# A change to a kernel

A Trainium2 kernel in Tile for eight cores. Each change is traced through the code before it is run; then its result is given, and at the end why.

## The inputs

From the reference program:

~~~python
kernel_name = 'mk_seq_preln_d1_jaxref_r8_078685'
_drawn_inputs = setup_float32
def setup_float32(seed: int=0):
    np.random.seed(seed)
    _w = jnp.asarray
    def _L0_attn_setup():
        import jax, jax.numpy as jnp
        import numpy as np
        E = 128
        H = 16
        D = E // H
        WIN = 32
        STRIDE = 128
        G = 1
        B = 2
        L = 4097
        key = jax.random.key(0)
        ks = jax.random.split(key, 9)
        s = 0.02
        return {'hidden_states': jax.random.normal(ks[0], (B, L, E), jnp.float32), 'Wq': jax.random.normal(ks[1], (E, E), jnp.float32) * s, 'bq': jnp.zeros((E,), jnp.float32), 'Wk': jax.random.normal(ks[2], (E, E), jnp.float32) * s, 'bk': jnp.zeros((E,), jnp.float32), 'Wv': jax.random.normal(ks[3], (E, E), jnp.float32) * s, 'bv': jnp.zeros((E,), jnp.float32), 'Wo': jax.random.normal(ks[4], (E, E), jnp.float32) * s, 'bo': jnp.zeros((E,), jnp.float32)}
    _L0_attn_in = _L0_attn_setup()
    def _L0_ffn_setup():
        import jax, jax.numpy as jnp
        import numpy as np
        NUM_EXPERTS = 8
        TOP_K = 2
        key = jax.random.key(0)
        ks = jax.random.split(key, 5)
        B, L, E, H, N = (2, 256, 128, 256, NUM_EXPERTS)
        return {'x': jax.random.normal(ks[0], (B, L, E), dtype=jnp.float32), 'gate_kernel': jax.random.normal(ks[1], (E, N), dtype=jnp.float32) / np.sqrt(E), 'w0_kernel': jax.random.normal(ks[2], (N, E, H), dtype=jnp.float32) / np.sqrt(E), 'w1_kernel': jax.random.normal(ks[3], (N, E, H), dtype=jnp.float32) / np.sqrt(E), 'wo_kernel': jax.random.normal(ks[4], (N, H, E), dtype=jnp.float32) / np.sqrt(H)}
    _L0_ffn_in = _L0_ffn_setup()
    _d = {'L0_attn_hidden_states': _L0_attn_in['hidden_states'], 'L0_attn_Wq': _L0_attn_in['Wq'], 'L0_attn_bq': _L0_attn_in['bq'], 'L0_attn_Wk': _L0_attn_in['Wk'], 'L0_attn_bk': _L0_attn_in['bk'], 'L0_attn_Wv': _L0_attn_in['Wv'], 'L0_attn_bv': _L0_attn_in['bv'], 'L0_attn_Wo': _L0_attn_in['Wo'], 'L0_attn_bo': _L0_attn_in['bo'], 'L0_ffn_gate_kernel': _L0_ffn_in['gate_kernel'], 'L0_ffn_w0_kernel': _L0_ffn_in['w0_kernel'], 'L0_ffn_w1_kernel': _L0_ffn_in['w1_kernel'], 'L0_ffn_wo_kernel': _L0_ffn_in['wo_kernel']}
    _x0 = _d['L0_attn_hidden_states']
    _d['L0_attn_hidden_states'] = jax.random.normal(jax.random.fold_in(jax.random.key(0), 1), (32, 256, 128), dtype=_x0.dtype)
    del _x0
    return _d
def setup_float32(seed=0):
    import zlib
    import numpy as np
    out = dict(_drawn_inputs(seed))
    spreads = {'L0_attn_bq': (0.0, 0.8),
     'L0_attn_bk': (0.0, 0.8),
     'L0_attn_bv': (0.0, 0.317),
     'L0_attn_bo': (0.0, 0.1)}
    factors = {'L0_attn_Wq': 8.0, 'L0_attn_Wk': 8.0, 'L0_attn_Wv': 3.586}
    for name, (base, spread) in spreads.items():
        noise = np.random.default_rng([zlib.crc32(name.encode()), seed]).standard_normal(out[name].shape)
        drawn = base * np.exp(spread * noise) if base else spread * noise
        out[name] = jnp.asarray(drawn.astype(out[name].dtype))
    for name, factor in factors.items():
        out[name] = (out[name] * factor).astype(out[name].dtype)
    return out
def setup_inputs():
    return {k: jnp.asarray(v).astype(jnp.bfloat16) for k, v in setup_float32(0).items()}
~~~

## The kernel

This version passes the check below. Lines that stand in the diff are not repeated here, as marked.

~~~python
from concourse import mybir
import concourse.bass as bass
F32 = mybir.dt.float32
BF16 = mybir.dt.bfloat16
I32 = mybir.dt.int32
OP = mybir.AluOpType
AF = mybir.ActivationFunctionType
AX = mybir.AxisListType
P = 128
E = 128
NH = 16
NEXP = 8
EPS = 1e-5
PRE = "L0_attn_"
# ... lines 15 to 22 stand in the diff
    return [
        (0, 0, 32, 33),
        (1, 0, 16, 97),
        (1, 64, 16, 161),
        (3, 0, 16, 1),
        (3, 64, 16, 129),
        (2, 0, 31, 193),
    ]
def kernel(tc, ins, outs):
    nc = tc.nc
    out = outs[0]
    x = ins[PRE + "hidden_states"]
    from contextlib import ExitStack
    with ExitStack() as st:
        cp = st.enter_context(tc.sbuf_pool(name="const", bufs=1))
        wk = st.enter_context(tc.sbuf_pool(name="work", bufs=2))
        ap_ = st.enter_context(tc.sbuf_pool(name="apool", bufs=10))
        mp = st.enter_context(tc.sbuf_pool(name="mpool", bufs=5))
        xp = st.enter_context(tc.sbuf_pool(name="xpool", bufs=3))
        ph = st.enter_context(tc.psum_pool(name="ph", bufs=2))
        pu = st.enter_context(tc.psum_pool(name="pu", bufs=2))
        pb = st.enter_context(tc.psum_pool(name="pb", bufs=1))
        st.enter_context(tc.manual_schedule(engines={nc.tensor.engine, nc.vector.engine, nc.scalar.engine,
                                                     nc.gpsimd.engine}))
        xs = cp.tile([P, 8, E], BF16, name="xs")
        xn = cp.tile([P, 4, 2 * E], BF16, name="xn")
        bo_b = cp.tile([P, E], BF16, name="bo_b")
        G = cp.tile([E, NEXP], BF16, name="G")
        w0 = cp.tile([E, NEXP, 256], BF16, name="w0")
        w1 = cp.tile([E, NEXP, 256], BF16, name="w1")
        wo = cp.tile([P, NEXP, 2, E], BF16, name="wo")
        w0d = ins[FFN + "w0_kernel"][:, :, :].rearrange("n e h -> e n h")
        w1d = ins[FFN + "w1_kernel"][:, :, :].rearrange("n e h -> e n h")
        wod = ins[FFN + "wo_kernel"][:, :, :].rearrange("n (c h) e -> h n c e", c=2)
        W = {k: cp.tile([E, E], BF16, name=k) for k in ("Wq", "Wk", "Wv", "Wo")}
        B = {k: cp.tile([E, 1], BF16, name=k) for k in ("bq", "bk", "bv")}
        warm = cp.tile([P, 512], BF16, name="warm")
        nc.vector.memset(warm[:].bitcast(F32), 0.0)
        def load_x(eng, i):
            T, p0, n, t0 = _pieces()[i]
            eng.dma_start(out=xs[p0:p0 + 4 * n, 2 * T:2 * T + 2, :],
                          in_=x[:, t0:t0 + 2 * n, :].rearrange("s (i j) f -> s i (j f)", j=2))
        def load_w(eng, k):
# ... lines 66 to 92 stand in the diff
        for i in range(WARM):
# ... lines 94 to 101 stand in the diff
        nc.gpsimd.memset(hm16[:], 1.0)
        nc.gpsimd.affine_select(out=hm16[:], in_=hm16[:], compare_op=OP.is_ge, fill=0.0,
# ... lines 104 to 124 stand in the diff
        nc.gpsimd.affine_select(out=hmBv, in_=hmBv, compare_op=OP.is_ge, fill=0.0,
# ... lines 126 to 142 stand in the diff
            nc.vector.reduce_sum(out=gm4[:], in_=hm16[:].rearrange("p (g h) -> p g h", g=4), axis=AX.X)
            nc.vector.tensor_scalar(out=gm4[:], in0=gm4[:], scalar1=8.0 ** -0.5, scalar2=None, op0=OP.mult)
        def bias_consts():
# ... lines 146 to 151 stand in the diff
            nc.vector.tensor_copy(out=bf["bv"][:], in_=B["bv"][:])
        def rsqrt(dst, var, n):
            v = wk.tile([P, 8], F32, name="rs_v")[:, :n]
            t = wk.tile([P, 8], F32, name="rs_t")[:, :n]
            y = wk.tile([P, 8], F32, name="rs_y")[:, :n]
            nc.vector.tensor_scalar(out=v, in0=var, scalar1=EPS, scalar2=None, op0=OP.add)
            nc.vector.tensor_scalar(out=y.bitcast(I32), in0=v.bitcast(I32), scalar1=-0.5,
                                    scalar2=1597463007.0, op0=OP.mult, op1=OP.add)
            for i in range(2):
                nc.vector.scalar_tensor_tensor(out=t, in0=y, scalar=-0.5, in1=y, op0=OP.mult, op1=OP.mult)
                nc.vector.tensor_tensor(out=t, in0=t, in1=v, op=OP.mult)
                nc.vector.scalar_tensor_tensor(out=(dst if i == 1 else y), in0=t, scalar=1.5, in1=y,
                                               op0=OP.add, op1=OP.mult)
        class Norm:
            def __init__(self, name, n):
                self.st6 = cp.tile([P, n, 6], F32, name=name + "6")
                self.mv = cp.tile([P, n, 2], F32, name=name + "m")
                self.rs = cp.tile([P, n], F32, name=name + "r")
                self.n = n
            def stats(self, idx, srcs):
                for i, src in zip(idx, srcs):
                    nc.vector.bn_stats(out=self.st6[:, i, :], in_=src)
                for i in idx:
                    nc.vector.bn_aggr(out=self.mv[:, i, :], in_=self.st6[:, i, :])
            def rsqrt(self):
                rsqrt(self.rs[:], self.mv[:, :, 1], self.n)
            def apply(self, i, src, dst):
                nc.vector.tensor_scalar(out=dst, in0=src, scalar1=self.mv[:, i, 0:1],
                                        scalar2=self.rs[:, i:i + 1], op0=OP.subtract, op1=OP.mult)
        y = [pb.tile([P, 4, E], F32, name="y0"), None]
        h2 = cp.tile([P, 8, E], BF16, name="h2")
        h2T = cp.tile([E, 8 * P], BF16, name="h2T")
        ysb = cp.tile([P, 8, E], BF16, name="ysb")
        def residual(T):
            dst = y[T // 2][:, 2 * (T % 2):2 * (T % 2) + 2, :]
            nc.tensor.matmul(dst, lhsT=ident[:], rhs=xs[:, 2 * T:2 * T + 2, :], start=(T % 2 == 0), stop=False,
                             skip_group_check=True)
            nc.tensor.matmul(dst, lhsT=mean_m[:], rhs=bo_b[:].unsqueeze(1).broadcast_to([P, 2, E]),
                             start=False, stop=False, skip_group_check=True)
        def h2_to_cols(c, half, t):
            for i in (2 * half, 2 * half + 1):
                nc.tensor.transpose(out=t[:, i, :], in_=h2[:, 4 * c + i, :], identity=ident[:])
            o = 512 * c + 256 * half
            nc.scalar.copy(out=h2T[:, o:o + 256], in_=t[:, 2 * half:2 * half + 2, :].rearrange("p a b -> p (a b)"))
        gd = [nc.dram_tensor("gates%d" % c, [NEXP, 512], BF16) for c in range(2)]
        gbc = cp.tile([P, NEXP, 512], BF16, name="gbc0"), cp.tile([P, NEXP, 512], BF16, name="gbc1")
        gT = [cp.tile([8, 512], BF16, name="gT%d" % c) for c in range(2)]
        lgt = {}
        def gate_logits(c):
            lg = lgt[c] = pu.tile([P, 4, NEXP], F32, name="u")
# ... lines 202 to 230 stand in the diff
                hi = min(lo + 2, NEXP)
                nc.sync.dma_start(out=gbc[c][:, lo:hi, :],
                                  in_=gd[c][lo:hi, :].unsqueeze(0).broadcast_to([P, hi - lo, 512]))
        xg = {}
        a_t = {}
# ... lines 236 to 248 stand in the diff
            nc.tensor.matmul(a0[:], lhsT=w0[:, e, k * P:k * P + P], rhs=h2T[:, 512 * c:512 * c + 512],
                             start=True, stop=True)
            a_t[c, u] = ap_.tile([P, 512], BF16, name="a")
            nc.scalar.activation(out=a_t[c, u][:], in_=a0[:], func=AF.Silu)
        def H1(c, u):
            e, k = divmod(u, 2)
            a1_t[c, u] = pu.tile([P, 512], F32, name="u")
            nc.tensor.matmul(a1_t[c, u][:], lhsT=w1[:, e, k * P:k * P + P], rhs=xg[c, e][:], start=True, stop=True)
        def MUL(c, u):
            m = m_t[c, u] = mp.tile([P, 512], BF16, name="mm")
            if u in OFF[c]:
                ub = mp.tile([P, 512], BF16, name="ub")
                nc.scalar.copy(out=ub[:], in_=a1_t[c, u][:])
                nc.gpsimd.tensor_tensor(out=m[:], in0=a_t[c, u][:], in1=ub[:], op=OP.mult)
            else:
                nc.vector.tensor_tensor(out=m[:], in0=a_t[c, u][:], in1=a1_t[c, u][:], op=OP.mult)
        def Y(c, u):
            e, k = divmod(u, 2)
# ... lines 267 to 296 stand in the diff
        u_g = cp.tile([P, 4, 16], BF16, name="u_g")
        ex = cp.tile([P, 2, 16, 32], BF16, name="ex")
        gex = cp.tile([64, 256], BF16, name="gex")
        gsu = cp.tile([64, 1], F32, name="gsu")
        pT = cp.tile([P, 2, 4, P], BF16, name="pT")
        cx = cp.tile([P, 8, 4, 8], BF16, name="cx")
        rsj = nx.rs[:].rearrange("p (s j) -> p j s", j=2).unsqueeze(3).broadcast_to([P, 2, 4, 16])
# ... lines 304 to 311 stand in the diff
            nc.tensor.matmul(wc[:, 1, :], lhsT=cen[:], rhs=W["Wv"][:], start=True, stop=True)
        def wkv_evac():
            nc.scalar.copy(out=wkv[:], in_=S["wc"][:])
        def qk_mm():
            qk = S["qk"] = pb.tile([P, 2, 256], F32, name="n")
# ... lines 317 to 335 stand in the diff
        def vbm(w):
            nc.vector.tensor_tensor(out=vb[:, 4 * w:4 * w + 4, :, 0:32],
# ... lines 338 to 346 stand in the diff
                                    op0=OP.add, op1=OP.mult)
            gqm = S["gqm"] = wk.tile([P, 4, 16], BF16, name="gqm")
            nc.vector.tensor_tensor(out=gqm[:], in0=gqs[:].broadcast_to([P, 4, 16]),
# ... lines 350 to 357 stand in the diff
        def up_mm():
            nc.tensor.matmul(S["gl"][:, 16:80], lhsT=wkv[:, 0, :], rhs=S["gqm"][:], start=True, stop=True)
# ... lines 360 to 366 stand in the diff
            nc.scalar.copy(out=xnT[:], in_=S["xt"][:])
        def rmax(w):
            nc.vector.reduce_max(out=nmx[w][:, :, 0], in_=S["sc%d" % w][:].rearrange("p g h k -> p (g h) k"), axis=AX.X,
                                 negate=True)
        def sub(w):
            nc.tensor.matmul(S["sc%d" % w][:].rearrange("p g h k -> p (g h) k"), lhsT=ident[:],
                             rhs=nmx[w][:].broadcast_to([P, 16, 32]), start=False, stop=True, skip_group_check=True)
        def sT_mm():
            sT = S["gl"][:, 80:208].rearrange("p (j s h) -> p j s h", j=2, s=4)
            for s in range(4):
                for j in range(2):
                    nc.tensor.matmul(sT[:, j, s, :], lhsT=xnT[:, 2 * s + j, :], rhs=u_g[:, s, :], start=True, stop=True)
        def sT_scale():
            sT = S["gl"][:, 80:208].rearrange("p (j s h) -> p j s h", j=2, s=4)
            sTr = S["sTr"] = wk.tile([P, 2, 4, 16], F32, name="sTr")
            nc.vector.tensor_tensor(out=sTr[:], in0=sT, in1=rsj, op=OP.mult)
        def gs_mm():
            gs = S["gl"][0:64, 208:464]
            for j in range(2):
                nc.tensor.matmul(gs[:, 128 * j:128 * j + 128], lhsT=S["sTr"][:, j].rearrange("p s h -> p (s h)"),
                                 rhs=identf[:], start=True, stop=True)
        def gmax():
            S["gmx"] = wk.tile([64, 1], F32, name="gmx")
            nc.vector.reduce_max(out=S["gmx"][:], in_=S["gl"][0:64, 208:464], axis=AX.X, negate=True)
        def exps():
            for w in range(2):
                nc.scalar.activation(out=ex[:, w], in_=S["sc%d" % w][:].rearrange("p g h k -> p (g h) k"), func=AF.Exp)
            nc.scalar.activation(out=gex[:], in_=S["gl"][0:64, 208:464], func=AF.Exp, bias=S["gmx"][:], accum_out=gsu[:])
        def gnorm():
            gri = wk.tile([64, 1], F32, name="gri")
            nc.vector.reciprocal(out=gri[:], in_=gsu[:])
            S["gpr"] = wk.tile([64, 256], BF16, name="gpr")
            nc.vector.tensor_scalar(out=S["gpr"][:], in0=gex[:], scalar1=gri[:], scalar2=None, op0=OP.mult)
        def ex_tr():
            tp = S["tp"] = pb.tile([P, 2, 4, P], BF16, name="m")
            for w in range(2):
                for g in range(4):
                    nc.tensor.transpose(out=tp[:, w, g, :],
                                        in_=ex[:, w, 4 * g:4 * g + 4, :].rearrange("p h k -> p (h k)"),
                                        identity=ident[:])
        def gp_tr():
            gtp = S["gtp"] = pb.tile([P, 2, 64], BF16, name="g")
            for j in range(2):
                nc.tensor.transpose(out=gtp[:, j, :], in_=S["gpr"][:, 128 * j:128 * j + 128],
                                    identity=ident[0:64, 0:64])
        def pT_evac():
            for w in range(2):
                nc.scalar.copy(out=pT[:, w], in_=S["tp"][:, w])
        def gpT_scale():
            gpT = S["gpT"] = wk.tile([P, 2, 4, 16], BF16, name="gpT")
            nc.vector.tensor_tensor(out=gpT[:], in0=S["gtp"][:].rearrange("p j (s h) -> p j s h", s=4), in1=rsj,
                                    op=OP.mult)
        def gm_mm():
            S["gl3"] = pb.tile([P, 128], F32, name="g")
            for s in range(4):
                for j in range(2):
                    nc.tensor.matmul(S["gl3"][:, 16 * s:16 * s + 16], lhsT=xnv[:, 2 * s + j, :],
                                     rhs=S["gpT"][:, j, s, :], start=(j == 0), stop=(j == 1))
        def av_mm():
            av = S["av"] = pb.tile([P, 2, 4, 36], F32, name="m")
            for w in range(2):
                for s in range(4):
                    for g in range(4):
                        nc.tensor.matmul(av[32 * s:32 * s + 32, w, g, :], lhsT=pT[:, w, g, 32 * s:32 * s + 32],
                                         rhs=vb[:, 4 * w + s, g, :], start=True, stop=True, skip_group_check=True)
        def res_b():
            y[1] = pb.tile([P, 4, E], F32, name="n")
            residual(2)
            residual(3)
        def gm_evac():
            gms = S["gms"] = wk.tile([P, 64], BF16, name="gms")
            nc.vector.tensor_copy(out=gms[:], in_=S["gl3"][:, 0:64])
        def av_norm():
            av = S["av"][:].rearrange("p w g c -> p (w g) c")
            ri = wk.tile([P, 8, 4, 1], F32, name="ri")
            nc.vector.reciprocal(out=ri[:, :, :, 0], in_=av[:, :, 32:36])
            nc.vector.tensor_tensor(out=cx[:], in0=av[:, :, 0:32].rearrange("p b (h d) -> p b h d", h=4),
                                    in1=ri[:].broadcast_to([P, 8, 4, 8]), op=OP.mult)
        def gc_mm():
            nc.tensor.matmul(S["gl3"][:, 64:128], lhsT=wkv[:, 1, :], rhs=S["gms"][:], start=True, stop=True)
        def cx_tr():
            ct = S["ct"] = pb.tile([P, 2, P], BF16, name="m")
            for w in range(2):
                nc.tensor.transpose(out=ct[:, w, :], in_=cx[:, 4 * w:4 * w + 4].rearrange("p g h d -> p (g h d)"),
                                    identity=ident[:])
        def ctx_evac():
            ctx = S["ctx"] = cp.tile([P, 2, 8, 16], BF16, name="ctx")
            nc.scalar.activation(out=ctx[:].rearrange("f j b i -> f b j i"),
                                 in_=S["ct"][:].rearrange("f w (s j i) -> f (w s) j i", s=4, j=2),
                                 func=AF.Identity, bias=bf["bv"][:])
        def gctx():
            gcm = wk.tile([P, 4, 16], F32, name="gcm")
            nc.vector.tensor_tensor(out=gcm[:], in0=S["gl3"][:, 64:128].rearrange("p (s h) -> p s h", s=4),
                                    in1=hm16[:].unsqueeze(1).broadcast_to([P, 4, 16]), op=OP.mult)
            gcs = wk.tile([P, 4], F32, name="gcs")
            nc.vector.reduce_sum(out=gcs[:], in_=gcm[:], axis=AX.X)
            nc.vector.tensor_scalar(out=ctxD[:, 124:128], in0=gcs[:], scalar1=bf["bv"][:], scalar2=None, op0=OP.add)
        def out_win():
            for j in range(2):
                nc.tensor.matmul(y[1][:, 2 + j, :], lhsT=S["ctx"][:, j].rearrange("f b i -> f (b i)"), rhs=W["Wo"][:],
                                 start=False, stop=False, skip_group_check=True)
# ... lines 468 to 500 stand in the diff
            for (t_, p0, n, t0) in _pieces():
                if t_ != T:
                    continue
                for s in range(4):
                    dst = out[:, t0:t0 + 2 * n, :].rearrange("(r s) (i j) f -> s i r (j f)", s=4, j=2)[s]
                    (nc.sync if (s % 2 == 0 or T < 2) else nc.scalar).dma_start(
                        out=dst, in_=every[p0 + s * n:p0 + (s + 1) * n, c, :, o:o + 256])
            if T == 2:
                for j in range(2):
                    dst = out[:, 255 * j, :].rearrange("(r s) f -> s r f", s=4)
                    nc.sync.dma_start(out=dst, in_=every[124:128, c, :, o + 128 * j:o + 128 * j + 128])
        def exchange(c):
            with tc.collective(replica_groups=[list(range(8))], shared_outs=[every[:, c]], sems=1) as cc:
                (recv,) = cc.sems
                inc = cc.remote_dma_broadcast_einops(
                    every[:, c], ysb[:, 4 * c:4 * c + 4, :].rearrange("p a f -> p (a f)"),
                    remote_sem=recv, repeat="R p f -> S p R f")
# ... lines 518 to 564 stand in the diff
                        H1(c, u + 1)
# ... lines 566 to 582 stand in the diff
~~~

## The check

Each version is built for the chip and then run in the instruction-level simulator with its race detector on. The run must end, and the outputs must be finite and agree with the reference within bounds. A version can fail by a data race, a semaphore race, a deadlock, NaN or inf, wrong values, a read of memory that it has not written, or a refusal by the build. The simulator fills memory that was never written with NaN and refuses most reads of bytes that still belong to an earlier tile. Tile gives a tile its slot at its first write; tiles of one tag take their slots in the order in which the code first writes them, while other ready work may be reordered; a deadlock over slots is found when the kernel is built.

## Change 1, to the kernel above

~~~diff
--- before.py
+++ after.py
@@ -15,8 +15,7 @@
 FFN = "L0_ffn_"
 NSEL = (2, 2)
 OFF = ({1, 3, 5, 7, 12, 14}, {3, 8})
-WARM = 5
-FIRST = 2
+WARM = 6
 def input_shard_spec():
     return {PRE + "hidden_states": (("core_a", "core_b", "hbm"), None, None)}
 def _pieces():
@@ -66,27 +65,26 @@
             eng.dma_start(out=W[k][:], in_=ins[PRE + k][:, :])
         def load_b(eng, k):
             eng.dma_start(out=B[k][:], in_=ins[PRE + k][:].unsqueeze(1))
+        load_x(nc.sync, 3)
+        load_x(nc.sync, 4)
         load_x(nc.sync, 0)
-        nc.gpsimd.dma_start(out=bo_b[:], in_=ins[PRE + "bo"][:].unsqueeze(0).broadcast_to([P, E]))
+        load_w(nc.scalar, "Wk")
+        load_w(nc.scalar, "Wq")
         load_x(nc.sync, 1)
-        nc.gpsimd.dma_start(out=w0[:, 0:2, :], in_=w0d[:, 0:2, :])
-        load_x(nc.scalar, 2)
-        load_x(nc.sync, 3)
-        nc.scalar.dma_start(out=G[:], in_=ins[FFN + "gate_kernel"][:, :])
-        load_x(nc.sync, 4)
-        nc.gpsimd.dma_start(out=w1[:, 0:2, :], in_=w1d[:, 0:2, :])
-        load_w(nc.scalar, "Wq")
+        load_x(nc.sync, 2)
+        load_b(nc.sync, "bk")
+        load_b(nc.sync, "bq")
         nc.sync.dma_start(out=xs[124:128, 4:6, :], in_=x[:, 0::255, :])
-        load_w(nc.scalar, "Wk")
+        nc.sync.dma_start(out=G[:], in_=ins[FFN + "gate_kernel"][:, :])
+        nc.sync.dma_start(out=xn[:], in_=x[:, :, :].rearrange("s (p j) f -> p s (j f)", j=2))
+        load_w(nc.sync, "Wv")
         load_x(nc.sync, 5)
-        nc.gpsimd.dma_start(out=w0[:, 2:5, :], in_=w0d[:, 2:5, :])
-        nc.sync.dma_start(out=xn[:], in_=x[:, :, :].rearrange("s (p j) f -> p s (j f)", j=2))
-        load_b(nc.sync, "bq")
-        load_b(nc.sync, "bk")
-        load_w(nc.sync, "Wv")
         for c in range(2):
             nc.sync.dma_start(out=wo[:, 0:4, c, :], in_=wod[:, 0:4, c, :])
         load_b(nc.sync, "bv")
+        load_w(nc.sync, "Wo")
+        for c in range(2):
+            nc.sync.dma_start(out=wo[:, 4:8, c, :], in_=wod[:, 4:8, c, :])
         dmy = cp.tile([P, 1], F32, name="dmy")
         nc.scalar.activation(out=dmy[:], in_=warm[:, 0:1], func=AF.Silu)
         wps = pb.tile([P, 512], F32, name="m")
@@ -94,8 +92,10 @@
             nc.tensor.matmul(wps[:], lhsT=warm[:, 0:P], rhs=warm[:], start=True, stop=True)
         ident = cp.tile([P, P], BF16, name="ident")
         nc.gpsimd.memset(ident[:], 0.0)
+        nc.gpsimd.dma_start(out=bo_b[:], in_=ins[PRE + "bo"][:].unsqueeze(0).broadcast_to([P, E]))
         nc.gpsimd.affine_select(out=ident[:], in_=ident[:], compare_op=OP.not_equal, fill=1.0,
                                 base=0, pattern=[[-1, P]], channel_multiplier=1)
+        nc.gpsimd.dma_start(out=w0[:, 0:2, :], in_=w0d[:, 0:2, :])
         mean_m = cp.tile([P, P], BF16, name="mean_m")
         nc.gpsimd.memset(mean_m[:], 1.0 / P)
         hm16 = cp.tile([P, NH], F32, name="hm16")
@@ -104,21 +104,17 @@
                                 base=0, pattern=[[-8, NH]], channel_multiplier=1)
         nc.gpsimd.affine_select(out=hm16[:], in_=hm16[:], compare_op=OP.is_ge, fill=0.0,
                                 base=7, pattern=[[8, NH]], channel_multiplier=-1)
-        nc.gpsimd.dma_start(out=w1[:, 2:5, :], in_=w1d[:, 2:5, :])
+        nc.gpsimd.dma_start(out=w1[:, 0:2, :], in_=w1d[:, 0:2, :])
         hid = cp.tile([P, P], BF16, name="hid")
         nc.gpsimd.memset(hid[:], 0.0)
         nc.gpsimd.affine_select(out=hid[:], in_=hid[:], compare_op=OP.not_equal, fill=0.5,
                                 base=0, pattern=[[-1, P]], channel_multiplier=1)
-        sel = cp.tile([NEXP, NEXP, P], BF16, name="sel")
-        nc.gpsimd.memset(sel[:], 1.0)
-        nc.gpsimd.affine_select(out=sel[:], in_=sel[:], compare_op=OP.is_equal, fill=0.0,
-                                base=0, pattern=[[-1, NEXP], [0, P]], channel_multiplier=1)
-        nc.gpsimd.dma_start(out=w0[:, 5:8, :], in_=w0d[:, 5:8, :])
+        nc.gpsimd.dma_start(out=w0[:, 2:5, :], in_=w0d[:, 2:5, :])
         cen = cp.tile([P, P], BF16, name="cen")
         nc.gpsimd.tensor_tensor(out=cen[:], in0=ident[:], in1=mean_m[:], op=OP.subtract)
         identf = cp.tile([P, P], F32, name="identf")
         nc.gpsimd.tensor_copy(out=identf[:], in_=ident[:])
-        nc.gpsimd.dma_start(out=w1[:, 5:8, :], in_=w1d[:, 5:8, :])
+        nc.gpsimd.dma_start(out=w1[:, 2:5, :], in_=w1d[:, 2:5, :])
         hmB = cp.tile([P, E], BF16, name="hmB")
         hmBv = hmB[:].rearrange("p (g h d) -> p g h d", g=4, h=4)
         nc.gpsimd.memset(hmB[:], 1.0)
@@ -126,17 +122,21 @@
                                 base=0, pattern=[[0, 4], [-32, 4], [0, 8]], channel_multiplier=1)
         nc.gpsimd.affine_select(out=hmBv, in_=hmBv, compare_op=OP.is_ge, fill=0.0,
                                 base=31, pattern=[[0, 4], [32, 4], [0, 8]], channel_multiplier=-1)
+        nc.gpsimd.dma_start(out=w0[:, 5:8, :], in_=w0d[:, 5:8, :])
+        nc.gpsimd.dma_start(out=w1[:, 5:8, :], in_=w1d[:, 5:8, :])
+        sel = cp.tile([NEXP, NEXP, P], BF16, name="sel")
+        nc.gpsimd.memset(sel[:], 1.0)
+        nc.gpsimd.affine_select(out=sel[:], in_=sel[:], compare_op=OP.is_equal, fill=0.0,
+                                base=0, pattern=[[-1, NEXP], [0, P]], channel_multiplier=1)
         vb = cp.tile([P, 8, 4, 36], BF16, name="vb")
         nc.gpsimd.tensor_copy(out=vb[:, :, :, 32:36],
                               in_=hmBv[:, :, :, 0].unsqueeze(1).broadcast_to([P, 8, 4, 4]))
-        for c in range(2):
-            nc.gpsimd.dma_start(out=wo[:, 4:8, c, :], in_=wod[:, 4:8, c, :])
-        load_w(nc.gpsimd, "Wo")
         ctxD = cp.tile([P, P], BF16, name="ctxD")
         nc.gpsimd.memset(ctxD[:], 0.0)
         hm4 = cp.tile([P, 4], F32, name="hm4")
         gm4 = cp.tile([P, 4], F32, name="gm4")
         bqg = cp.tile([P, 4], F32, name="bqg")
+        bkh = cp.tile([P, 4], F32, name="bkh")
         bf = {}
         def small_consts():
             nc.vector.reduce_sum(out=hm4[:], in_=hm16[:].rearrange("p (g h) -> p h g", g=4), axis=AX.X)
@@ -146,6 +146,7 @@
             for k in ("bq", "bk"):
                 bf[k] = cp.tile([E, 1], F32, name=k + "f")
                 nc.vector.tensor_copy(out=bf[k][:], in_=B[k][:])
+            nc.vector.tensor_scalar(out=bkh[:], in0=hm4[:], scalar1=bf["bk"][:], scalar2=None, op0=OP.mult)
             nc.vector.tensor_scalar(out=bqg[:], in0=gm4[:], scalar1=bf["bq"][:], scalar2=None, op0=OP.mult)
         def bias_v():
             bf["bv"] = cp.tile([E, 1], F32, name="bvf")
@@ -202,29 +203,30 @@
             for i in range(4):
                 s0 = (4 * c + i) * P
                 nc.tensor.matmul(lg[:, i, :], lhsT=h2T[:, s0:s0 + P], rhs=G[:], start=True, stop=True)
-        def gate_a(c):
+        def gate_max(c):
             lg = lgt[c]
-            m8 = wk.tile([P, 4, 8], F32, name="m8")
+            m8 = lgt[c, 1] = wk.tile([P, 4, 8], F32, name="m8")
             for i in range(4):
                 nc.vector.max(out=m8[:, i, :], in_=lg[:, i, :])
             sm = wk.tile([P, 4, 1], F32, name="sm")
             nc.vector.tensor_tensor(out=sm[:], in0=m8[:, :, 0:1], in1=m8[:, :, 1:2], op=OP.add)
-            d2 = wk.tile([P, 4, 8], F32, name="d2")
+            d2 = lgt[c, 2] = wk.tile([P, 4, 8], F32, name="d2")
             nc.vector.scalar_tensor_tensor(out=d2[:], in0=lg[:], scalar=2.0, in1=sm[:].broadcast_to([P, 4, 8]),
                                            op0=OP.mult, op1=OP.subtract)
-            th = wk.tile([P, 4, 8], F32, name="th")
-            nc.scalar.activation(out=th[:], in_=d2[:], func=AF.Tanh, scale=0.5)
-            mk = wk.tile([P, 4, 8], F32, name="mk")
+            mk = lgt[c, 3] = wk.tile([P, 4, 8], F32, name="mk")
             nc.vector.tensor_tensor(out=mk[:], in0=lg[:], in1=m8[:, :, 1:2].broadcast_to([P, 4, 8]), op=OP.is_ge)
-            lgt[c] = th, mk
-        def gate_b(c):
-            th, mk = lgt[c]
+        def gate_tanh(c):
+            th = lgt[c, 4] = wk.tile([P, 4, 8], F32, name="th")
+            nc.scalar.activation(out=th[:], in_=lgt[c, 2][:], func=AF.Tanh, scale=0.5)
+        def gate_g(c):
             g = wk.tile([P, 4, 8], BF16, name="g")
-            nc.vector.scalar_tensor_tensor(out=g[:], in0=th[:], scalar=1.0, in1=mk[:], op0=OP.add, op1=OP.mult)
-            gp = pu.tile([8, 4, P], F32, name="u")
+            nc.vector.scalar_tensor_tensor(out=g[:], in0=lgt[c, 4][:], scalar=1.0, in1=lgt[c, 3][:], op0=OP.add,
+                                           op1=OP.mult)
+            gp = lgt[c, 5] = pu.tile([8, 4, P], F32, name="u")
             for i in range(4):
                 nc.tensor.matmul(gp[:, i, :], lhsT=g[:, i, :], rhs=hid[:], start=True, stop=True)
-            nc.scalar.copy(out=gT[c][:], in_=gp[:].rearrange("p a b -> p (a b)"))
+        def gate_T(c):
+            nc.scalar.copy(out=gT[c][:], in_=lgt[c, 5][:].rearrange("p a b -> p (a b)"))
             nc.sync.dma_start(out=gd[c][:, :], in_=gT[c][:])
             n0 = NSEL[c]
             for lo in range(n0, NEXP, 2):
@@ -236,13 +238,17 @@
         a1_t = {}
         m_t = {}
         def GB(c, e):
-            gb = pu.tile([P, 512], F32, name="u")
+            gb = lgt[c, "b", e] = pu.tile([P, 512], F32, name="u")
             nc.tensor.matmul(gb[:], lhsT=sel[:, e, :], rhs=gT[c][:], start=True, stop=True)
-            nc.scalar.copy(out=gbc[c][:, e, :], in_=gb[:])
         def XG(c, e):
             cols = slice(512 * c, 512 * c + 512)
             xg[c, e] = xp.tile([P, 512], BF16, name="xg")
-            nc.gpsimd.tensor_tensor(out=xg[c, e][:], in0=h2T[:, cols], in1=gbc[c][:, e, :], op=OP.mult)
+            if e == 0:
+                nc.vector.tensor_tensor(out=xg[c, e][:], in0=h2T[:, cols], in1=lgt[c, "b", e][:], op=OP.mult)
+            else:
+                if e < NSEL[c]:
+                    nc.scalar.copy(out=gbc[c][:, e, :], in_=lgt[c, "b", e][:])
+                nc.gpsimd.tensor_tensor(out=xg[c, e][:], in0=h2T[:, cols], in1=gbc[c][:, e, :], op=OP.mult)
         def H0(c, u):
             e, k = divmod(u, 2)
             a0 = ph.tile([P, 512], F32, name="h")
@@ -267,30 +273,38 @@
             for i in range(4):
                 nc.tensor.matmul(y[c][:, i, :], lhsT=m_t[c, u][:, i * P:i * P + P], rhs=wo[:, e, k, :],
                                  start=False, stop=(u == 15), skip_group_check=True)
-        n1 = Norm("n1", 3)
+        n1 = Norm("n1", 2)
+        n1g = Norm("n1g", 1)
         nx = Norm("nx", 8)
         hs = cp.tile([P, 3, E], BF16, name="hs")
         hw = cp.tile([E, 2, 4, 2, 16], BF16, name="hw")
         h0 = cp.tile([E, 4], BF16, name="h0")
         xnv = xn[:].rearrange("p s (j f) -> p (s j) f", j=2)
         S = {}
-        def ln1():
-            sl = (4, 6, 7)
-            n1.stats((1, 2), (xs[:, 6, :], xs[:, 7, :]))
-            n1.stats((0,), (xs[:, 4, :],))
+        def ln1_win():
+            n1.stats((0, 1), (xs[:, 6, :], xs[:, 7, :]))
             n1.rsqrt()
-            for i in (1, 2, 0):
-                n1.apply(i, xs[:, sl[i], :], hs[:, i, :])
-            t = S["hsT"] = pb.tile([P, 3, P], BF16, name="m")
-            for i in (1, 2, 0):
+            for i in range(2):
+                n1.apply(i, xs[:, 6 + i, :], hs[:, i, :])
+        def hs_tr():
+            t = S["hsT"] = pb.tile([P, 2, P], BF16, name="m")
+            for i in range(2):
                 nc.tensor.transpose(out=t[:, i, :], in_=hs[:, i, :], identity=ident[:])
+        def ln1_glob():
+            n1g.stats((0,), (xs[:, 4, :],))
+            n1g.rsqrt()
+            n1g.apply(0, xs[:, 4, :], hs[:, 2, :])
+        def hg_tr():
+            t = S["hgT"] = pu.tile([P, P], BF16, name="u")
+            nc.tensor.transpose(out=t[:], in_=hs[:, 2, :], identity=ident[:])
+        def h0_evac():
+            nc.vector.tensor_copy(out=h0[:], in_=S["hgT"][:, 124:128])
         def nxs(lo, hi):
             nx.stats(range(lo, hi), [xnv[:, i, :] for i in range(lo, hi)])
         hwf = hw[:].rearrange("f w s j i -> f (w s j i)")
         wkv = cp.tile([P, 2, P], BF16, name="wkv")
         qm = cp.tile([P, 4, 256], BF16, name="qm")
         km = cp.tile([P, 4, 256], BF16, name="km")
-        kb = cp.tile([P, 256], BF16, name="kb")
         hr = cp.tile([E, 8, 4, 32], BF16, name="hr")
         xnT = cp.tile([E, 8, P], BF16, name="xnT")
         nmx = [cp.tile([P, 16, 1], BF16, name="nmx%d" % w) for w in range(2)]
@@ -304,8 +318,7 @@
         def hw_evac():
             t = S["hsT"]
             nc.scalar.copy(out=hw[:].rearrange("f w s j i -> f (w s) j i"),
-                           in_=t[:, 1:3, :].rearrange("f j (b i) -> f b j i", i=16))
-            nc.vector.tensor_copy(out=h0[:], in_=t[:, 0, 124:128])
+                           in_=t[:].rearrange("f j (b i) -> f b j i", i=16))
         def wc_mm():
             wc = S["wc"] = pb.tile([P, 2, P], F32, name="g")
             nc.tensor.matmul(wc[:, 0, :], lhsT=W["Wk"][:], rhs=cen[:], start=True, stop=True)
@@ -317,19 +330,21 @@
             nc.tensor.matmul(qk[:, 1, :], lhsT=W["Wk"][:], rhs=hwf, start=True, stop=True)
             nc.tensor.matmul(qk[:, 0, :], lhsT=W["Wq"][:], rhs=hwf, start=True, stop=True)
         def hr_copy():
-            nc.vector.tensor_copy(out=hr[:], in_=hw[:].rearrange("f w s j i -> f (w s) (j i)").unsqueeze(2)
+            nc.gpsimd.tensor_copy(out=hr[:], in_=hw[:].rearrange("f w s j i -> f (w s) (j i)").unsqueeze(2)
                                   .broadcast_to([E, 8, 4, 32]))
         def qk_evac():
             qk = S["qk"]
-            nc.scalar.activation(out=kb[:], in_=qk[:, 1, :], func=AF.Identity, bias=bf["bk"][:])
+            for h in range(4):
+                nc.scalar.activation(out=km[:, h, :], in_=qk[:, 1, :], func=AF.Identity, scale=hm4[:, h:h + 1],
+                                     bias=bkh[:, h:h + 1])
             for g in range(4):
                 nc.scalar.activation(out=qm[:, g, :], in_=qk[:, 0, :], func=AF.Identity, scale=gm4[:, g:g + 1],
                                      bias=bqg[:, g:g + 1])
         def gq_mm():
             S["gl"] = pb.tile([P, 512], F32, name="g")
             nc.tensor.matmul(S["gl"][:, 0:4], lhsT=W["Wq"][:], rhs=h0[:], start=True, stop=True)
-        def vp(w, tag):
-            t = S["vp%d" % w] = pb.tile([P, 4, P], F32, name=tag)
+        def vp(w):
+            t = S["vp%d" % w] = pu.tile([P, 4, P], F32, name="u")
             for s in range(4):
                 nc.tensor.matmul(t[:, s, :], lhsT=hr[:, 4 * w + s].rearrange("f h k -> f (h k)"), rhs=W["Wv"][:],
                                  start=True, stop=True)
@@ -338,9 +353,6 @@
                                     in0=S["vp%d" % w][:].rearrange("p s (g c) -> p s g c", g=4),
                                     in1=hmB[:].rearrange("p (g c) -> p g c", g=4).unsqueeze(1)
                                     .broadcast_to([P, 4, 4, 32]), op=OP.mult)
-        def km_mul():
-            for h in range(4):
-                nc.vector.tensor_scalar(out=km[:, h, :], in0=kb[:], scalar1=hm4[:, h:h + 1], scalar2=None, op0=OP.mult)
         def gq_mask():
             gqs = wk.tile([P, 4, 1], F32, name="gqs")
             nc.vector.tensor_scalar(out=gqs[:, :, 0], in0=S["gl"][:, 0:4], scalar1=bf["bq"][:], scalar2=8.0 ** -0.5,
@@ -350,8 +362,8 @@
                                     in1=hm16[:].unsqueeze(1).broadcast_to([P, 4, 16]), op=OP.mult)
         def scores(w, tag):
             sc = S["sc%d" % w] = pb.tile([P, 4, 4, 32], F32, name=tag)
-            for s in range(4):
-                for g in range(4):
+            for g in range(4):
+                for s in range(4):
                     o = 128 * w + 32 * s
                     nc.tensor.matmul(sc[32 * s:32 * s + 32, g, :, :], lhsT=qm[:, g, o:o + 32],
                                      rhs=km[:, :, o:o + 32], start=(g == 0), stop=False, skip_group_check=True)
@@ -360,7 +372,7 @@
         def u_evac():
             nc.vector.tensor_copy(out=u_g[:], in_=S["gl"][:, 16:80].rearrange("p (s h) -> p s h", s=4))
         def xt_pe():
-            xt = S["xt"] = pb.tile([P, 8, P], BF16, name="m")
+            xt = S["xt"] = pu.tile([P, 8, P], BF16, name="u")
             for i in range(8):
                 nc.tensor.transpose(out=xt[:, i, :], in_=xnv[:, i, :], identity=ident[:])
         def xt_evac():
@@ -468,33 +480,14 @@
         def out_glob():
             nc.tensor.matmul(y[1][:, 0, :], lhsT=ctxD[:], rhs=W["Wo"][:], start=False, stop=False,
                              skip_group_check=True)
-        n2a = [Norm("n2a%d" % T, 2) for T in range(2)]
+        n2a = Norm("n2a", 4)
         n2b = Norm("n2b", 4)
-        def ln2_b():
-            n2b.stats((2, 3, 0), [y[1][:, i, :] for i in (2, 3, 0)])
-            n2b.rsqrt()
-            t = pb.tile([P, 4, P], BF16, name="m")
-            for h in range(2):
-                for i in (2 * h, 2 * h + 1):
-                    n2b.apply(i, y[1][:, i, :], h2[:, 4 + i, :])
-                h2_to_cols(1, h, t)
-        t = pb.tile([P, 4, P], BF16, name="g")
-        for T in range(2):
-            residual(T)
-            n2a[T].stats((0, 1), (y[0][:, 2 * T, :], y[0][:, 2 * T + 1, :]))
-            n2a[T].rsqrt()
-            for i in range(2):
-                n2a[T].apply(i, y[0][:, 2 * T + i, :], h2[:, 2 * T + i, :])
-            h2_to_cols(0, T, t)
-        gate_logits(0)
-        for u in range(4):
-            H0(0, u)
-        gate_a(0)
-        small_consts()
-        gate_b(0)
-        for e in range(NSEL[0]):
-            GB(0, e)
-        ln1()
+        def ln2_apply(c, nm, h):
+            if h == 0:
+                S["h2T"] = pb.tile([P, 4, P], BF16, name=("g", "m")[c])
+            for i in (2 * h, 2 * h + 1):
+                nm.apply(i, y[c][:, i, :], h2[:, 4 * c + i, :])
+            h2_to_cols(c, h, S["h2T"])
         every = cp.tile([P, 2, 8, 512], BF16, name="every")
         def store(T):
             c, o = T // 2, (T % 2) * 256
@@ -518,47 +511,19 @@
                 cc.wait_inc(recv, inc, acquire=[every[:, c]])
             store(2 * c)
             store(2 * c + 1)
-        hops = [
-            [hw_evac, wc_mm, bias_consts],
-            [qk_mm, wkv_evac, hr_copy],
-            [gq_mm, lambda: vp(0, "m"), qk_evac, lambda: nxs(0, 2)],
-            [km_mul, gq_mask, lambda: vbm(0)],
-            [lambda: scores(0, "n"), up_mm, xt_pe, lambda: nxs(2, 4)],
-            [u_evac, lambda: rmax(0), xt_evac],
-            [lambda: sub(0), lambda: vp(1, "m"), lambda: nxs(4, 6)],
-            [sT_mm, lambda: vbm(1), lambda: nxs(6, 8), nx.rsqrt],
-            [lambda: scores(1, "m"), sT_scale],
-            [gs_mm, lambda: rmax(1)],
-            [lambda: sub(1), gmax],
-            [exps, bias_v],
-            [],
-            [ex_tr, gnorm],
-            [gp_tr, pT_evac, res_b],
-            [av_mm, gpT_scale, lambda: n2b.stats((1,), (y[1][:, 1, :],))],
-            [gm_mm, av_norm],
-            [cx_tr, gm_evac],
-            [gc_mm, ctx_evac],
-            [out_win, gctx],
-            [out_glob],
-            [ln2_b],
-        ]
-        def pipeline(c, first, hops, lead):
+        def ffn_steps(c, nh, lead):
+            H1(c, 0)
+            yield
             due = {}
-            nh = 4
-            n = max(len(hops), first + 16 + 3)
-            for t in range(n):
-                if t < len(hops):
-                    for f in hops[t]:
-                        f()
-                u = t - first
+            for t in range(16 + 3):
+                u = t
                 while nh < 16 and nh <= u + lead:
                     H0(c, nh)
                     nh += 1
-                if u == -1:
-                    XG(c, 0)
-                    H1(c, 0)
-                if 0 <= u < 16:
-                    if u % 2 == 0 and u < 14:
+                    if nh <= u + lead:
+                        yield
+                if u < 16:
+                    if u % 2 == 0 and u < 14 and (c, u // 2 + 1) not in xg:
                         XG(c, u // 2 + 1)
                     MUL(c, u)
                     if u < 15:
@@ -566,17 +531,88 @@
                     due.setdefault(t + (3 if u in OFF[c] else 1), []).append(u)
                 for v in due.get(t, ()):
                     Y(c, v)
-        pipeline(0, FIRST, hops, 7)
+                yield
+        small_consts()
+        residual(0)
+        ln1_win()
+        hs_tr()
+        residual(1)
+        hw_evac()
+        bias_consts()
+        qk_mm()
+        n2a.stats(range(4), [y[0][:, i, :] for i in range(4)])
+        qk_evac()
+        n2a.rsqrt()
+        ln2_apply(0, n2a, 0)
+        scores(0, "m")
+        ln2_apply(0, n2a, 1)
+        gate_logits(0)
+        H0(0, 0)
+        rmax(0)
+        gate_max(0)
+        gate_tanh(0)
+        scores(1, "n")
+        H0(0, 1)
+        hr_copy()
+        ln1_glob()
+        sub(0)
+        gate_g(0)
+        hg_tr()
+        wc_mm()
+        gate_T(0)
+        rmax(1)
+        h0_evac()
+        GB(0, 0)
+        XG(0, 0)
+        vp(0)
+        H0(0, 2)
+        sub(1)
+        wkv_evac()
+        gq_mm()
+        hops = [
+            [gq_mask, lambda: vbm(0), lambda: GB(0, 1), lambda: XG(0, 1), lambda: H0(0, 3)],
+            [up_mm, lambda: vp(1), lambda: nxs(0, 4)],
+            [u_evac, lambda: vbm(1), xt_pe],
+            [xt_evac, lambda: nxs(4, 8), nx.rsqrt],
+            [sT_mm],
+            [sT_scale],
+            [gs_mm],
+            [gmax],
+            [exps, bias_v],
+            [],
+            [ex_tr, gnorm],
+            [pT_evac, gp_tr, res_b],
+            [av_mm, gpT_scale, lambda: n2b.stats((1,), (y[1][:, 1, :],))],
+            [gm_mm, av_norm],
+            [cx_tr, gm_evac],
+            [ctx_evac, gc_mm],
+            [out_win, gctx],
+            [out_glob],
+            [lambda: n2b.stats((2, 3, 0), [y[1][:, i, :] for i in (2, 3, 0)])],
+            [n2b.rsqrt, lambda: ln2_apply(1, n2b, 0)],
+            [lambda: ln2_apply(1, n2b, 1)],
+            [lambda: gate_logits(1), lambda: gate_max(1)],
+            [lambda: gate_tanh(1)],
+            [lambda: gate_g(1)],
+            [lambda: gate_T(1)],
+        ]
+        fa = ffn_steps(0, 4, 6)
+        for i, hop in enumerate(hops):
+            for f in hop:
+                f()
+            if i >= 2:
+                next(fa, None)
+        for _ in fa:
+            pass
         nc.scalar.copy(out=ysb[:, 0:4, :], in_=y[0][:])
-        gate_logits(1)
         for u in range(4):
             H0(1, u)
-        gate_a(1)
-        exchange(0)
-        gate_b(1)
         for e in range(NSEL[1]):
             GB(1, e)
-        pipeline(1, 1, [], 7)
+            XG(1, e)
+        exchange(0)
+        for _ in ffn_steps(1, 4, 6):
+            pass
         nc.scalar.copy(out=ysb[:, 4:6, :], in_=y[1][:, 0:2, :])
         nc.vector.tensor_copy(out=ysb[:, 6:8, :], in_=y[1][:, 2:4, :])
         exchange(1)
~~~

### Trace

1. The hunks, in order.
 - Constants: `WARM` becomes 6 and `FIRST` goes.
 - Loads: x pieces, weights and biases are reordered across the sync, scalar and gpsimd queues; `sel` is built later; `bkh` [P,4] F32 is added.
 - Gate: `gate_a`/`gate_b` split into `gate_max`, `gate_tanh`, `gate_g`, `gate_T`, with tiles kept in `lgt`.
 - `GB`/`XG`: for e=0 the vector engine multiplies straight from PSUM tag "u"; otherwise a scalar copy into `gbc` comes first.
 - LN1: split into `n1` (2) and `n1g` (1); `hsT` is [P,2,P] in "m"; new `hgT` in "u".
 - Attention: `hr_copy` moves to gpsimd; `km` is made on ScalarE and `kb`, `km_mul` go; `vp` and `xt` move to "u"; the `scores` loops swap.
 - LN2: one `n2a` of 4, and `ln2_apply`.
 - Driver: `pipeline` becomes the generator `ffn_steps`, and the order of calls is new.

2. Is every loaded buffer still filled? x pieces 3, 4, 0, 1, 2, 5 make all six, and `xs[124:128, 4:6, :]` stays. `Wk`, `Wq`, `Wv`, `Wo`, three biases, `G`, `xn` and `bo_b` appear once each. `w0` and `w1` arrive as 0:2, 2:5, 5:8; `wo` as 0:4 and 4:8 for both c. Nothing is missing.

3. New names. `bkh` is written in `bias_consts` from `hm4` (written in `small_consts`, called first) and `bf["bk"]` (the line above). `qk_evac` follows. The new `km` is `hm4*qk + hm4*bk`, equal to `(qk+bk)*hm4`. The Trainium skill says an ACTIVATE computes func(scale·in + bias), with per-partition pointers allowed for both. Equivalent.

4. LN1 indices. The old tile had slots 4, 6, 7 at 0, 1, 2, and `hw_evac` read `t[:, 1:3, :]`. The new `hsT` holds slots 6, 7 at 0, 1 and is read whole. `hs[:, 2, :]` is slot 4; `hgT[:, 124:128]` replaces `t[:, 0, 124:128]`. Piece 5 fills partitions 0..123 of that slot and the extra DMA fills 124..127, so the transpose reads only written rows. Norm tags `n1g6`, `n1gm`, `n1gr` collide with nothing.

5. Tag "m" (one bank). Users in order: `wps`, `hsT`, `sc0`, `tp`, `av`, `ct`, `h2T(1)`. `hsT` is read last by `hw_evac`, before `scores(0, "m")`. `sc0` is read last by `exps` in hop 8, and `ex_tr` is hop 10. `tp` is evacuated before `av_mm`, `av` by `av_norm` before `cx_tr`, `ct` by `ctx_evac` in hop 15, and `ln2_apply(1, n2b, 0)` is hop 19. Each last reader precedes the next first write.

6. Tag "n": `qk`, `sc1`, `y[1]`. `qk_evac` precedes `scores(1, "n")`; `exps` (hop 8) precedes `res_b` (hop 11). Tag "g": `h2T(0)` with both halves copied before `wc_mm`; `wkv_evac` before `gq_mm`; `gl` read last in `exps` before `gp_tr`; `gpT_scale` (hop 12) before `gm_mm` (hop 13). No wait points forward.

7. Tag "u", two slots, is the crowded one. First writes: lg(0), gp(0), hgT, GB(0,0), vp0, GB(0,1), vp1, xt, H1(0,0), H1(0,1).
 - hgT needs lg, whose last reader is `mk` in `gate_max(0)`, earlier.
 - GB(0,0) needs gp, read by `gate_T(0)`, earlier.
 - vp0 needs hgT, read by `h0_evac`, earlier.
 - GB(0,1) needs GB(0,0), read by `XG(0, 0)` on vector, earlier.
 - vp1 needs vp0, read by `vbm(0)` in hop 0.
 - xt needs GB(0,1), read by the scalar copy inside `XG(0, 1)`.
 - H1(0,0), from `next(fa)` after hop 2, needs vp1, read by `vbm(1)`, issued earlier in hop 2.
 - H1(0,1) needs xt, read by `xt_evac` in hop 3.
 From there MUL(u) precedes H1(u+2). No cycle arises.

8. Generator by hand. i=2 gives H1(0,0). With nh=4, lead=6, trip t=0 makes H0(4), H0(5), H0(6) over i=3, 4, 5, then MUL(0) and H1(1). After that t = i−5. A middle trip, t=4 at i=9: H0(10), XG(0,3), MUL(4), H1(5), Y(0,1). `xg` has three slots, and XG(0,3) takes that of XG(0,0), whose readers H1(0), H1(1) are past. MUL(15) falls at i=20. Does `gate_logits(1)` in hop 21 meet a live "u" tile? No, both are free by then. t=18 falls at i=23, so hop 24 meets an ended generator and `next(fa, None)` absorbs it. Tag "a" holds at most seven live tiles ahead of MUL out of ten.

9. Last Y. u=14 is in `OFF[0]` and falls due at t=17, after u=15 with `stop=True` at t=16. The Trainium skill says last_mm has no observable effect, so Y(0,14) still accumulates; the `ysb` copy is traced after the drain loop.

10. `scores` swapped. `start=(g == 0)`: each s writes its own 32-partition quadrant, M=32. With g outer, all four quadrants get their clearing matmul first, then g=1..3 with bits clear in their columns. The Trainium skill gives the zero region as the bank times the quadrants written, so no quadrant clears another. Neighbouring matmuls are now different column tiles of one bank, on disjoint partitions; all use K=128, so row tiles do not differ.

11. `y[0]`. `residual(0)` starts the bank and `residual(1)` has start False on other columns, whose bits are clear: overwritten. Stats now follow both. `ln2_apply(0, ...)` reads finish before the first Y(0,·). For `y[1]`, `res_b` begins and `out_win`/`out_glob` accumulate; hop 18 stats rows 2, 3, 0, and row 1 was done in hop 12.

12. Engine legality. `XG` e=0 on vector has one PSUM input and one SBUF input, the allowed number. `hr_copy` on gpsimd reads SBUF `hw` and writes SBUF `hr`; no PSUM. The gpsimd `XG` reads `gbc`: column 1 comes from the scalar copy, columns 2..7 by DMA from `n0`=2; column 0 is never read. `hgT`, `vp`, `xt` fit 2 KiB each (256, 2048, 2048 bytes).

13. Exchange. `exchange(0)` now stands after `gate_T(1)`, so the gate DMAs come before its wait; `ysb[:, 0:4]` is written before it. `store` and the collective lines are unchanged.

14. Weighing: the riskiest access is tag "u" shared by gate, vp, xt and H1, closed by `vbm(1)` preceding the first `next(fa, None)` and `xt_evac` preceding H1(0,1). No step reached a failure. A clean run is expected.

Verdict before the run: it passes the check (chance of passing: 86 in 100).

### Result

The version passed the check.

## Why change 1 passed

A near version deadlocked:

~~~text
concourse.bass_interp.DeadlockException: Deadlock detected!
Tile u_445 (needed by I-446, InstMatmult from kernel.py::349) is waiting for a slot of tag 'u' (without tag= or offset=, a tile's tag is its name) of pool 'pu' (bufs=2); all of that tag's slots are held by u_418, u_438.
If the tiles on a line above must be live at the same time, raise bufs= for their tag or give some of them another tag.
Core 0, ins I-447, InstMatmult from kernel.py::349 deadlocked waiting for instruction I-446, InstMatmult from kernel.py::349 to start in instruction I-447
[cut]
~~~

From that version to this one:

~~~diff
--- before.py
+++ after.py
@@ -513,5 +513,4 @@
             store(2 * c + 1)
         def ffn_steps(c, nh, lead):
-            XG(c, 0)
             H1(c, 0)
             yield
@@ -525,5 +524,5 @@
                         yield
                 if u < 16:
-                    if u % 2 == 0 and u < 14:
+                    if u % 2 == 0 and u < 14 and (c, u // 2 + 1) not in xg:
                         XG(c, u // 2 + 1)
                     MUL(c, u)
@@ -565,4 +564,5 @@
         h0_evac()
         GB(0, 0)
+        XG(0, 0)
         vp(0)
         H0(0, 2)
@@ -571,5 +571,5 @@
         gq_mm()
         hops = [
-            [gq_mask, lambda: vbm(0), lambda: GB(0, 1), lambda: H0(0, 3)],
+            [gq_mask, lambda: vbm(0), lambda: GB(0, 1), lambda: XG(0, 1), lambda: H0(0, 3)],
             [up_mm, lambda: vp(1), lambda: nxs(0, 4)],
             [u_evac, lambda: vbm(1), xt_pe],
@@ -610,4 +610,5 @@
         for e in range(NSEL[1]):
             GB(1, e)
+            XG(1, e)
         exchange(0)
         for _ in ffn_steps(1, 4, 6):
~~~

The easiest place to break is tag "u" of pool `pu`, `bufs=2`, where `GB`, `vp`, `xt_pe` and `H1` take turns.

In the near version `GB(0, 0)` and `GB(0, 1)` were written in the prelude and hop 0, but their readers came later. `XG(c, 0)` stood at the head of `ffn_steps`, first advanced after hop 2, and `XG(0, 1)` stood at its trip 0. `vbm(0)` freed the first `vp` tile, and `GB(0, 1)` took that slot. `vp(1)` in hop 1 then had no slot. `XG(0, 0)` is a vector instruction that stands after `vbm(1)`, and `vbm(1)` waits for `vp(1)`: a cycle.

The message fits. The message names no function, but the hunk headers place line 349, which lies above the first line that differs, at the matmul in the loop of `vp`. If tiles and instructions are numbered in one count and `GB(0, 0)` has tile u_418, counting on through the printed calls gives u_438 to `GB(0, 1)` and u_445 to `vp(1)`, with I-446 and I-447 its first two matmuls.

`XG(0, 0)` now follows `GB(0, 0)`, and `lambda: XG(0, 1)` follows `lambda: GB(0, 1)`. Each PSUM tile is therefore read (by the vector multiply, and by the scalar copy into `gbc`) ahead of the work that needs its slot. The test `(c, u // 2 + 1) not in xg` keeps `XG(0, 1)` from running twice.

The rule, from the message and the stated check: a tile gets its slot at first write, and the slot frees only after its readers.

The trace in hindsight. Step 7 decided it: it paired each first write of "u" through `H1(0,1)` with the earlier read that frees a slot, including `XG(0, 0)` before `GB(0, 1)` and the scalar copy in `XG(0, 1)` before `xt`. Step 8's counts hold on recount: trip 0 completes at i=5, MUL(15) falls at i=20, t=18 at i=23. Step 1 is too wide where it says that a scalar copy into `gbc` comes first for every e other than 0: `if e < NSEL[c]` makes that copy for e=1 only, and columns 2..7 come by DMA, as step 12 says. Step 13's "its wait" is loose: `cc.wait_inc` as written here only declares the count and holds no engine, and this core's later accesses of `every[:, c]`, the reads in `store`, wait for it.

The pass settles the slot order and, for the simulator, the exchange; behaviour on a chip was not run.

To carry over. When several uses share one PSUM tag with two slots in a hand-ordered schedule, list the first writes in code order and check that the last reader of each tile is issued before the work that needs its slot, a reader inside a generator counting at the trip that issues it.
